# A change to a kernel

A Trainium2 kernel in raw Bass for eight cores. Each change is traced through the code before it is run; then its result is given, and at the end why.

## The inputs

The reference program's inputs, by name, type and shape, before any split over the cores:

~~~text
x: float32 [32, 100, 256]
ctx_1024: float32 [32, 361, 256]
mask_BxS2_if1: int32 [32, 361]
g_xattn: float32 [2]
g_ffn: float32 [2]
L0_xattn_Wq: float32 [256, 256]
L0_xattn_bq: float32 [256]
L0_xattn_Wk: float32 [256, 256]
L0_xattn_bk: float32 [256]
L0_xattn_Wv: float32 [256, 256]
L0_xattn_bv: float32 [256]
L0_xattn_Wo: float32 [256, 256]
L0_xattn_bo: float32 [256]
L0_ffn_w_gate: float32 [768, 256]
L0_ffn_w_up: float32 [768, 256]
L0_ffn_w_down: float32 [256, 768]
L1_xattn_wq: float32 [256, 256]
L1_xattn_wk: float32 [256, 256]
L1_xattn_wv: float32 [256, 256]
L1_xattn_wo: float32 [256, 256]
L1_xattn_rel_bias: float32 [32, 16]
L1_ffn_weight: float32 [256, 256]
~~~

## The kernel

This version passes the check below. Parts that the changes do not touch are left out, as marked.

~~~python
from contextlib import ExitStack, contextmanager
import concourse.bass as bass
from concourse import mybir
F32 = mybir.dt.float32
BF16 = mybir.dt.bfloat16
F32R = mybir.dt.float32r
I32 = mybir.dt.int32
I16 = mybir.dt.int16
U16 = mybir.dt.uint16
ALU = mybir.AluOpType
ACT = mybir.ActivationFunctionType
AX_X = mybir.AxisListType.X
CORES = 8
B, T, D = 32, 100, 256
OWN = B // CORES
# ... lines 16 to 18 left out
C = D // 128
# ... lines 20 to 22 left out
G = 4
NG = B // G
GT = G * T
KC = 121
NKC = 3
PARTS = 3
# ... lines 29 to 65 left out
def stage_setup0(nc, ap, dram, keep, x_first, c_first):
    with ExitStack() as ctx:
        sb = lambda n, s, d=F32: ctx.enter_context(nc.sbuf_tensor(n, s, d))
# ... lines 69 to 92 left out
        with nc.Block() as block:
# ... lines 94 to 115 left out
            def _(dve):
# ... lines 117 to 121 left out
                for n, w in enumerate(raw):
                    dve.wait_ge(high_ready, n + 1)
                    dve.scalar_tensor_tensor(out=keep[w][1][:, :, :], in0=raw[w][:, :, :],
                                             scalar=DK ** -0.5 if w == "wq" else 1.0, in1=keep[w][0][:, :, :],
                                             op0=ALU.mult, op1=ALU.subtract).then_inc(built, 1)
# ... lines 127 to 130 left out
            def _(pool):
                nc.gpsimd.memset(keep["neg_half"][:, :], -0.5).then_inc(built, 1)
# ... lines 133 to 153 left out
def quantise_weights(pool, w4, k, scaled, chain):
# ... lines 155 to 165 left out
    elif step == 1:
        done = pool.tensor_scalar(q, q, ROUND, ROUND, ALU.add, ALU.subtract)
# ... lines 168 to 172 left out
def stage_attn0(nc, ap, dram, keep, w4, ffw, w_gate, xnT, x_first, c_first, c_parts):
# ... lines 174 to 189 left out
    with ExitStack() as ctx:
        sb = lambda n, s, d=F32: ctx.enter_context(nc.sbuf_tensor("b_" + n, s, d))
# ... lines 192 to 198 left out
        st0, mv0, ve0, rstd0 = sb("st0", [T, G, 6]), sb("mv0", [T, G, 2]), sb("ve0", [T, G]), sb("rstd0", [T, G])
# ... lines 200 to 202 left out
        kp, qp = ring("kp", 2, [128, PARTS, C, GT], BF16), ring("qp", 2, [128, PARTS, C, GT], BF16)
# ... lines 204 to 223 left out
        (piece_mm, hi_ready, rest_ready, mid_ready, lo_ready, v_ready, turned, stats0, aggr0, var_eps0, rstd0_ready, xn0_ready,
         w_loaded, ones) = [sem(n) for n in (
             "piece_mm", "hi", "rest", "mid", "lo", "v", "turned", "stats0", "aggr0", "var_eps0", "rstd0", "xn0", "w_loaded",
# ... lines 227 to 275 left out
        with nc.Block() as block:
            @block.sync
            def _(sp):
# ... lines 279 to 313 left out
                def piece(j):
# ... lines 315 to 334 left out
                    if i == K1 + 1 and g > 0:
                        sp.wait_ge(lo_ready, 2 * g)
                        store_parts("q0", qp, g - 1, q_stored)
# ... lines 338 to 551 left out
            def _(act):
# ... lines 553 to 561 left out
                def normalise(g):
                    act.wait_ge(rstd0_ready, g + 1)
                    wait_from_one(act, piece_mm, PIECES * (g - 1) + X1 + 1)
                    for b in range(G):
                        nc.scalar.activation(xn0[:, b, :], x[g % XSLOTS][:, b, :], ACT.Identity, bias=off0[:, b:b + 1],
                                             scale=rstd0[:, b:b + 1]).then_inc(xn0_ready, 1)
                def piece(j):
                    g, i = divmod(j, PIECES)
                    if i == K0 and 0 < g <= NG:
                        middle(g - 1, qp, qrest, 1)
# ... lines 572 to 596 left out
                    elif i in (Q0, Q1):
                        high(j, qp, i - Q0, "bq", q_stored)
# ... lines 599 to 661 left out
            def _(dve):
                def c_below(g):
                    dve.wait_ge(c_high, g + 1)
                    dve.tensor_tensor(c_parts[1], c[g % 2][:, :, :, :].rearrange("p c b n -> p c (b n)"), c_parts[0],
                                      ALU.subtract).then_inc(c_low, 1)
# ... lines 667 to 674 left out
                def below(j, parts, m, bias, rest, n):
# ... lines 676 to 678 left out
                    dve.scalar_tensor_tensor(out=rest[:, m, :], in0=bank(j)[:, 0:GT], scalar=keep[bias][:, m:m + 1],
                                             in1=parts[g % 2][:, 0, m, :], op0=ALU.add, op1=ALU.subtract)\
                        .then_inc(rest_ready, 1)
                def normalise(g, i):
# ... lines 683 to 687 left out
                    elif i == 2:
                        dve.wait_ge(stats0, G * (g + 1))
                        wait_from_one(dve, xn0_ready, G * g)
                        wait_from_one(dve, rstd0_ready, g)
# ... lines 692 to 694 left out
                        dve.tensor_scalar(ve0[:, :], mv0[:, :, 1], EPS, None, ALU.add).then_inc(var_eps0, 1)
                def piece(j):
                    if j >= OWN_FIRST:
                        n, i = divmod(j - OWN_FIRST, OWN_PIECES)
                        if i in (OK0, OK1):
                            dve.wait_ge(hi_ready, 4 * NG + 2 * n + i - OK0 + 1)
                            dve.wait_ge(lo_ready, 2 * NG + n)
                            dve.tensor_tensor(krest[:, i - OK0, 0:S], bank(j)[:, 0:S], kp[n % 2][:, 0, i - OK0, 0:S],
                                              ALU.subtract).then_inc(rest_ready, 1)
# ... lines 704 to 713 left out
                    if i in (K0, K1):
                        below(j, kp, i - K0, "bk", krest, 0)
# ... lines 716 to 725 left out
                    elif i in (X0, X1):
                        dve.wait_ge(turned, sum(BY_ACT(n) for n in range(j + 1)))
                        dve.tensor_tensor(xT[1][:, i - X0, :], bank(j)[:, 0:GT], xT[0][:, i - X0, :], ALU.subtract)\
                            .then_inc(x_low, 1)
                    elif i in (Q0, Q1):
                        below(j, qp, i - Q0, "bq", qrest, 1)
# ... lines 732 to 740 left out
                def greatest(t, h):
# ... lines 742 to 751 left out
                    dve.scalar_tensor_tensor(out=minus[:, STACK + HALF:ROWS], in0=top, scalar=-1.0,
                                             in1=minus[:, STACK:STACK + HALF], op0=ALU.mult, op1=ALU.subtract).then_inc(minus_ready, 1)
# ... lines 754 to 760 left out
                for t in range(B + 2):
# ... lines 762 to 797 left out
                    if tail:
                        dve.wait_ge(onT_ready, t)
                        wait_from_one(dve, xnT_ready, t - 1)
                        dve.tensor_tensor(onT[1][:, :, :], M_[:, 0:C * T].rearrange("p (c n) -> p c n", c=C), onT[0][:, :, :],
                                          ALU.subtract).then_inc(onT_low, 1)
# ... lines 803 to 808 left out
                    if t == B - 1:
                        dve.wait_ge(w_high, 1)
                        dve.tensor_tensor(w_gate[1][:, :], ffw["w_gate"][:, :], w_gate[0][:, :], ALU.subtract)\
                            .then_inc(w_low, 1)
            @block.gpsimd
            def _(pool):
                def turn_variance(g):
                    pool.wait_ge(var_eps0, g + 1)
                    wait_from_one(pool, xn0_ready, G * g)
                    pool.tensor_tensor(rstd0[:, :], ve0[:, :], keep["neg_half"][0:T, 0:G], ALU.pow).then_inc(pow0, 1)
                    pool.wait_ge(pow0, g + 1)
                    pool.tensor_tensor(off0[:, :], mv0[:, :, 0], rstd0[:, :], ALU.mult).then_inc(times0, 1)
                    pool.wait_ge(times0, g + 1)
                    pool.tensor_scalar(off0[:, :], off0[:, :], -1.0, None, ALU.mult).then_inc(rstd0_ready, 1)
# ... lines 823 to 830 left out
                def lowest(g, parts, rest, n):
                    pool.wait_ge(mid_ready, 2 * g + n + 1)
                    pool.tensor_tensor(parts[g % 2][:, 2, :, :], rest[:, :, :], parts[g % 2][:, 1, :, :], ALU.subtract)\
                        .then_inc(lo_ready, 1)
                def piece(j):
                    g, i = divmod(j, PIECES)
                    if j >= OWN_FIRST and (j - OWN_FIRST) % OWN_PIECES == OV1:
                        n = (j - OWN_FIRST) // OWN_PIECES
                        pool.wait_ge(mid_ready, 2 * NG + n + 1)
                        pool.tensor_tensor(kp[n % 2][:, 2, :, 0:S], krest[:, :, 0:S], kp[n % 2][:, 1, :, 0:S], ALU.subtract)\
                            .then_inc(lo_ready, 1)
                    if i == K1 and 0 < g <= NG:
                        lowest(g - 1, qp, qrest, 1)
# ... lines 844 to 854 left out
                for t in range(B + 2):
                    if t > 1:
                        pool.wait_ge(var_eps, t - 1)
                        wait_from_one(pool, xn_ready, t - 2)
                        pool.tensor_tensor(rstd[:, :], ve[:, :], keep["neg_half"][0:T, 0:1], ALU.pow).then_inc(pow1, 1)
# ... lines 860 to 875 left out
def stage_ffn(nc, ap, dram, keep, ffw, w_gate, xnT, up, gate, o_own, sc, late, early, early_loaded):
    with ExitStack() as ctx:
        sb = lambda n, s, d=F32: ctx.enter_context(nc.sbuf_tensor("c_" + n, s, d))
# ... lines 879 to 911 left out
        turn = lambda k: k % 3
        size_by_act = lambda k: k % 3 == 0
        with nc.Block() as block:
            @block.sync
            def _(sp):
# ... lines 917 to 920 left out
                sp.dma_start(early["wf"], ap["wf"].rearrange("(c p) n -> p c n", p=128)).then_inc(early_loaded["wf"], 16)
# ... lines 922 to 929 left out
            def _(pool):
                def split_again(t):
# ... lines 932 to 934 left out
                    pool.tensor_tensor(xq[t % 2][1][:, :, :], x(t), xq[t % 2][0][:, :, :], ALU.subtract).then_inc(xq_again, 1)
# ... lines 936 to 940 left out
                pool.tensor_tensor(w_gate[1][:, :], ffw["w_down"][:, :], w_gate[0][:, :], ALU.subtract).then_inc(down_low, 1)
                pool.wait_ge(both_scaled, 1)
                for k in range(CH):
                    if turn(k) == BY_POOL:
# ... lines 945 to 971 left out
            def _(act):
# ... lines 973 to 1010 left out
                for k in range(CH):
                    wait_from_one(act, o_ready, k - RING + 1)
                    nc.scalar.activation(go[k % RING], chunk(gate, k), ACT.Copy, scale=sc["inv"][:, 3:4]).then_inc(go_ready, 1)
                    if turn(k) == BY_ACT:
                        nc.scalar.activation(uo[k % RING], chunk(up, k), ACT.Copy, scale=sc["inv"][:, 2:3]).then_inc(uo_act, 1)
            @block.vector
            def _(dve):
# ... lines 1018 to 1033 left out
                def integers(t):
# ... lines 1035 to 1043 left out
                    dve.tensor_scalar(rows, rows, ROUND, None, ALU.subtract).then_inc(xi_ready, 1)
                def low(t):
                    dve.wait_ge(x_high, t + 1)
                    dve.tensor_tensor(xq[t % 2][1][:, :, :], x(group(0, t)), xq[t % 2][0][:, :, :], ALU.subtract)\
# ... lines 1048 to 1078 left out
                for t in range(NG):
# ... lines 1080 to 1083 left out
                    if t == 1:
                        dve.wait_ge(w_high, 1)
                        dve.tensor_tensor(w_up[1][:, :], ffw["w_up"][:, :], w_up[0][:, :], ALU.subtract).then_inc(w_low, 1)
# ... lines 1087 to 1114 left out
                for k in range(CH):
                    wait_from_one(dve, o_ready, k - RING + 1)
                    if turn(k) == BY_DVE:
                        dve.tensor_scalar(uo[k % RING], chunk(up, k), sc["inv"][:, 2:3], None, ALU.mult).then_inc(uo_dve, 1)
                    dve.wait_ge((uo_dve, uo_pool, uo_act)[turn(k)], k // 3 + 1)
# ... lines 1120 to 1131 left out
def stage_own(nc, ap, out, dram, keep, ffw, w_down, o_own, sc, early, early_loaded, stored):
# ... lines 1133 to 1135 left out
    with ExitStack() as ctx:
        sb = lambda n, s, d=F32: ctx.enter_context(nc.sbuf_tensor("h_" + n, s, d))
# ... lines 1138 to 1143 left out
        wq, wf, x1, bias, below = early["wq"], early["wf"], early["x1"], early["bias"], place("w_gate", 0)
        w1 = {"wo1": place("w_up", 0), "sign": sb("sign", [128, C, D])}
# ... lines 1146 to 1161 left out
        st0, mv0, ve0, rstd0 = sb("st0", [T, 1, 6]), sb("mv0", [T, 1, 2]), sb("ve0", [T, 1]), sb("rstd0", [T, 1])
        q32, qp = sb("q32", [128, C, T]), slots("qp", [128, PARTS, C, T], BF16)
# ... lines 1164 to 1168 left out
        x1_loaded, w_loaded, wf_loaded, bias_loaded = [early_loaded[n] for n in ("x1", "wq", "wf", "bias")]
        (wo_loaded, above, signed, o_ready0, oq_high, oq_ready,
         w_high, w_low, y_mm0, x2_ready, stats0, aggr0, var_eps0, rstd0_ready, rows_ready, rowsT_mm, r_high, r_ready, q_mm,
         q32_ready, q_hi, q_rest, q_mid, q_lo) = [sem(n) for n in (
             "wo_loaded", "above", "signed",
             "o0", "oq_high", "oq", "w_high", "w_low", "y_mm0", "x2", "stats0", "aggr0", "var_eps0", "rstd0", "rows", "rowsT_mm",
             "r_high", "r", "q_mm", "q32", "q_hi", "q_rest", "q_mid", "q_lo")]
# ... lines 1176 to 1186 left out
            return rest * t + (sum(n not in ON_PE for n in range(i)) if i >= 0 else
                               -sum(n not in ON_PE for n in range(2 * NP + i, 2 * NP)))
        QUARTER = H // 4
        def select(copy, u, part, done):
            heads = slice(QUARTER * part, QUARTER * (part + 1))
            copy(ks[u][STACK:ROWS, heads, :], keep["select"][STACK:ROWS, heads].rearrange("p (h n) -> p h n", n=1)
                 .to_broadcast([2 * HALF, QUARTER, S])).then_inc(done, 1)
        def back(u, k, n):
            return (u - n) % SLOTS, k + (u - n) // SLOTS
        with nc.Block() as block:
            @block.sync
            def _(sp):
                def load_v(t):
                    sp.dma_start(va[t][:, 0:2, :, :].rearrange("p a h d -> p a (h d)"),
                                 dram["v1"][t, 0:2 * KC, :].rearrange("(a p) n -> p a n", p=KC)).then_inc(v_loaded[t], 16)
                    sp.dma_start(va[t][0:S - 2 * KC, 2, :, :].rearrange("p h d -> p (h d)"),
                                 dram["v1"][t, 2 * KC:S, :]).then_inc(v_loaded[t], 16)
                load_stack(sp, ks[0], dram["k1"], K_ORDER, 0, loaded[0])
                sp.dma_start(w1["wo1"][:, :, :], ap["wo1"].rearrange("(c p) n -> p c n", p=128)).then_inc(wo_loaded, 16)
                load_v(0)
                load_stack(sp, ks[1], dram["k1"], K_ORDER, 1, loaded[1])
                def store_q(t):
                    sp.wait_ge(q_lo, t + 1)
                    sp.dma_start(dram["q1"][t].rearrange("a (m p) n -> p a m n", p=128), qp[t][:, :, :, :])\
                        .then_inc(q_stored[t], 16)
                def load_q(t):
                    sp.wait_ge(q_stored[t], 16)
                    load_stack(sp, qs[t], dram["q1"], Q_ORDER, t, loaded[t])
                store_q(0)
                store_q(1)
                load_q(0)
                load_q(1)
                for t in range(2, OWN):
                    store_q(t)
                    load_q(t)
                    load_stack(sp, ks[t], dram["k1"], K_ORDER, t, loaded[t])
                    load_v(t - 1)
                load_v(OWN - 1)
                for t in range(OWN):
                    sp.wait_ge(x4_ready, t + 1)
                    sp.dma_start(out[t, :, :], x4[t][:, :]).then_inc(stored[t], 16)
                for t in range(OWN):
                    sp.wait_ge(stored[t], 16)
            @block.tensor
            def _(pe):
                def down(t):
                    pe.wait_ge(oq_ready, t + 1)
                    wait_from_one(pe, x2_ready, t - 1)
                    split_product(nc, Y[t % 2], [lambda c, a=a: oq[t % 2][a][:, c, :] for a in range(2)],
                                  [lambda c, a=a: w_down[a][:, c * D:(c + 1) * D] for a in range(2)], FC).then_inc(y_mm0, 1)
                def turn(t):
                    pe.wait_ge(rows_ready, t + 1)
                    wait_from_one(pe, r_ready, t - 1)
                    for c in range(C):
                        last = transpose(nc, XT[t % 2][:, c, :], rows[:, c * 128:(c + 1) * 128], keep["ident"][0:T, 0:T])
                    last.then_inc(rowsT_mm, 1)
                def queries(t):
                    pe.wait_ge(w_low, 1)
                    pe.wait_ge(r_ready, t + 1)
                    wait_from_one(pe, q32_ready, t)
                    for m in range(C):
                        last = split_product(
# ... lines 1249 to 1261 stand in the diff
                        pe.wait_ge(loaded[u], 16 * NSTACK * (k + 1))
                    wait_from_one(pe, top_ready, n - 1)
                    nc.tensor.matmul(SC[j % 2][:, 0:S], qs[u][0:STACK, HALF * h + j, :], ks[u][0:STACK, HALF * h + j, :],
                                     start=True, stop=True).then_inc(s_mm, 1)
                def turn_minus(t, h):
                    pe.wait_ge(minus_ready, 2 * t + h + 1)
                    nc.tensor.matmul(OP[0:ROWS, 4 * T:5 * T], minus[:, :], keep["ones_ident"][0:T, :],
                                     start=True, stop=True, skip_group_check=True)\
                        .then_inc(m_mm, 1)
                def shifted(t, u, h, i):
                    n = 2 * NP * t + NP * h + i
                    if i == 0:
                        pe.wait_ge(m_ready, 2 * t + h + 1)
                    pair = NP * h + i
                    if (pair - 2) % (2 * NP) in ON_PE:
                        wait_from_one(pe, p_ready, n - 1)
                    else:
                        wait_from_one(pe, added, pairs_added(t, pair - 1))
                    for a in range(2):
                        head = HALF * h + 2 * i + a
                        if pair in ON_PE:
                            pe.wait_ge(bias_low, ON_PE.index(pair) + 1)
                            for low, part in enumerate(bias2):
                                nc.tensor.matmul(ST[i % 2][0:KC, a, 0:NKC * T], ident_r[:, :],
                                                 part[:, 2 * ON_PE.index(pair) + a, :], start=not low, stop=False,
                                                 skip_group_check=True)
                        for c in range(NKC):
                            rows = min(KC, S - c * KC)
                            last = nc.tensor.matmul(ST[i % 2][0:rows, a, c * T:(c + 1) * T],
                                                    ks[u][:, head, c * KC:c * KC + rows], qs[u][:, head, :],
                                                    start=pair not in ON_PE, stop=True, skip_group_check=True)
                    last.then_inc(st_mm, 1)
                def weighted_v(t, u, k, g, minus_read):
                    pe.wait_ge(m_ready, minus_read)
                    pe.wait_ge(p_ready, 2 * NP * t + 2 * g + 2)
                    if g == 0:
                        pe.wait_ge(v_loaded[u], 2 * 16 * (k + 1))
                        wait_from_one(pe, o_ready, t)
                    for c in range(NKC):
                        rows = min(KC, S - c * KC)
                        for j in range(4):
                            last = nc.tensor.matmul(OP[32 * j:32 * j + DV, g * T:(g + 1) * T],
                                                    va[u][0:rows, c, 4 * g + j, :],
                                                    p[(2 * g + j // 2) % NP][0:rows, j % 2, c * T:(c + 1) * T],
                                                    start=(c == 0), stop=(c == NKC - 1), tile_position=(0, 32 * j),
                                                    skip_group_check=True)
                    last.then_inc(pv_mm, 1)
                def turn_o(t):
                    pe.wait_ge(o_ready, t + 1)
                    wait_from_one(pe, x4_ready, t)
                    for g in range(4):
                        last = transpose(nc, M_[0:T, g * 128:(g + 1) * 128], o_sb[:, g * T:(g + 1) * T],
                                         keep["ident"][:, :])
                    last.then_inc(oT_mm, 1)
                def turn_rows(src, ready, t, done):
                    pe.wait_ge(ready, t + 1)
                    for c in range(C):
                        last = transpose(nc, M_[:, c * T:(c + 1) * T], src[:, c * 128:(c + 1) * 128],
                                         keep["ident"][0:T, 0:T])
                    last.then_inc(done, 1)
                def product(lhs, ready, w, t, done):
                    pe.wait_ge(ready, t + 1)
# ... lines 1324 to 1326 left out
                def step(t, u, k, main=True, ahead=True, tail=True, behind=True):
                    after = (t + 1, (u + 1) % SLOTS, k + (u + 1) // SLOTS)
                    for i in range(2 * NP):
# ... lines 1330 to 1340 left out
                        elif main and ahead:
                            if t == 0:
                                pe.wait_ge(selected1, 4)
                            else:
                                pe.wait_ge(selected, 4 if t == 1 else 6)
                            if t == SLOTS - 2:
                                pe.wait_ge(selected3, 2)
                            shifted(*after[0:2], 0, 0)
                        if i == 0 and behind:
                            pe.wait_ge(signed, 1)
                            product(xnT, xnT_ready, w1["sign"], t - 2, f_mm)
                        if i == 1 and tail:
                            weighted_v(t - 1, *back(u, k, 1), 3, 2 * t + (1 if main else 0))
                        if i == 3 and main:
                            weighted_v(t, u, k, 0, 2 * t + 2)
                        if i == 3 and tail:
                            turn_rows(on, on_ready, t - 1, onT_mm)
                        if i == 4 and tail:
                            pe.wait_ge(wo_loaded, 16)
                            product(onT, onT_ready, w1["wo1"], t - 1, y_mm)
                        if i == 5 and main:
                            weighted_v(t, u, k, 1, 2 * t + 2)
                            if ahead:
                                turn_minus(t + 1, 0)
                        if i == 7 and main:
                            weighted_v(t, u, k, 2, 2 * t + (3 if ahead else 2))
                        if i == 7 and tail:
                            turn_rows(xn, xn_ready, t - 1, xnT_mm)
                for j in range(HALF):
                    scores(0, 0, 0, 0, j)
                pe.wait_ge(zeroed, 4)
                turn_minus(0, 0)
                for j in range(HALF):
                    scores(0, 0, 0, 1, j)
                pe.wait_ge(selected0, 4)
                shifted(0, 0, 0, 0)
                for t in range(4):
                    step(t, t, 0, ahead=t < OWN - 1, tail=t > 0, behind=t > 1)
                for t in range(4, OWN + 2):
                    step(t, t % SLOTS, t // SLOTS, main=t < OWN, ahead=t < OWN - 1, tail=t <= OWN)
            @block.scalar
            def _(act):
                def quantise(t):
                    wait_from_one(act, oq_ready, t - 1)
                    nc.scalar.activation(o[t % 2][:, :, :], o_own[:, :, T * t:T * (t + 1)], ACT.Copy, scale=sc["inv"][:, 4:5])\
                        .then_inc(o_ready0, 1)
                    act.wait_ge(o_ready0, t + 1)
                    wait_from_one(act, y_mm0, t - 1)
                    nc.scalar.copy(oq[t % 2][0][:, :, :], o[t % 2][:, :, :]).then_inc(oq_high, 1)
                def rows_high(t):
                    act.wait_ge(rowsT_mm, t + 1)
                    wait_from_one(act, q_mm, t - 1)
                    nc.scalar.copy(r[t % 2][0][:, :, :], XT[t % 2]).then_inc(r_high, 1)
                def query_parts(t):
                    act.wait_ge(q_mm, t + 1)
                    wait_from_one(act, q_lo, t)
                    nc.scalar.copy(q32[:, :, :], QP).then_inc(q32_ready, 1)
                    act.wait_ge(q32_ready, t + 1)
                    nc.scalar.copy(qp[t][:, 0, :, :], q32[:, :, :]).then_inc(q_hi, 1)
                    act.wait_ge(q_rest, t + 1)
                    nc.scalar.copy(qp[t][:, 1, :, :], q32[:, :, :]).then_inc(q_mid, 1)
                quantise(0)
# ... lines 1403 to 1415 stand in the diff
                    act.wait_ge(m_mm, 2 * t + h + 1)
                    nc.scalar.copy(qs[u][STACK:ROWS, HALF * h:HALF * (h + 1), :],
                                   OP[STACK:ROWS, 4 * T:5 * T].rearrange("p (a n) -> p a n", a=1)
                                   .to_broadcast([2 * HALF, HALF, T])).then_inc(m_ready, 1)
                def turned_out(dst, mm, t, ready):
                    act.wait_ge(mm, t + 1)
                    nc.scalar.copy(dst[:, :, :], M_[:, 0:C * T].rearrange("p (c n) -> p c n", c=C)).then_inc(ready, 1)
                def step(t, u, k, main=True, ahead=True, tail=True):
                    for i in range(2 * NP):
                        if t == 0 and i % 2 == 0:
                            select(nc.scalar.copy, 1, i // 2, selected1)
                        if t == 1 and i in (0, 2):
                            select(nc.scalar.copy, SLOTS - 1, 2 + i // 2, selected3)
                        if i == 1 and tail:
                            act.wait_ge(pv_mm, 4 * t)
                            nc.scalar.copy(o_sb[:, :], OP[:, 0:4 * T]).then_inc(o_ready, 1)
                        if i == 2 and main:
                            place_minus(t, u, 1)
                        if i == 6 and main and ahead:
                            place_minus(t + 1, (u + 1) % SLOTS, 0)
                        if main and i in ON_PE:
                            act.wait_ge(st_mm, 2 * NP * t + i + 1)
                            wait_from_one(act, pv_mm, 4 * t + i // 2 - 1)
                            nc.scalar.activation(p[i % NP][:, :, :], ST[i % 2][0:KC, :, 0:NKC * T], ACT.Exp)\
                                .then_inc(p_ready, 1)
                        elif main:
                            act.wait_ge(added, pairs_added(t, i + 1))
                            nc.scalar.activation(p[i % NP][:, :, :], p[i % NP][:, :, :], ACT.Exp).then_inc(p_ready, 1)
                        if i == 3 and tail:
                            turned_out(onT, onT_mm, t - 1, onT_ready)
                        if i == 7 and tail:
                            turned_out(xnT, xnT_mm, t - 1, xnT_ready)
                place_minus(0, 0, 0)
                act.wait_ge(bias_loaded, 16 * len(BIAS_ROWS))
                nc.scalar.copy(ident_r[:, :], keep["ident"][0:KC, 0:KC]).then_inc(bias_high, 1)
                for n, pair in enumerate(ON_PE):
                    nc.scalar.copy(by_chunk(bias2[0][:, 2 * n:2 * n + 2, :]), turned(2 * pair, 2)).then_inc(bias_high, 1)
                for t in range(OWN + 1):
                    step(t, t % SLOTS, t // SLOTS, main=t < OWN, ahead=t < OWN - 1, tail=t > 0)
            @block.vector
            def _(dve):
                def oq_low(t):
                    dve.wait_ge(oq_high, t + 1)
                    dve.tensor_tensor(oq[t % 2][1][:, :, :], o[t % 2][:, :, :], oq[t % 2][0][:, :, :], ALU.subtract)\
                        .then_inc(oq_ready, 1)
                def finish(t):
                    dve.wait_ge(y_mm0, t + 1)
                    dve.scalar_tensor_tensor(out=x2[t][:, :], in0=Y[t % 2], scalar=sc["unit"][0:T, 2:3],
                                             in1=x1[:, t, :], op0=ALU.mult, op1=ALU.add).then_inc(x2_ready, 1)
                    dve.wait_ge(x2_ready, t + 1)
                    layernorm_stats(dve, lambda b: x2[t][:, :], 1, st0, mv0, ve0, (stats0, aggr0, var_eps0, go), t)
                def normalise(t):
                    dve.wait_ge(rstd0_ready, t + 1)
                    wait_from_one(dve, rowsT_mm, t)
                    dve.tensor_scalar(rows[:, :], x2[t][:, :], mv0[:, 0, 0:1], rstd0[:, 0:1], ALU.subtract, ALU.mult)\
                        .then_inc(rows_ready, 1)
                def rows_low(t):
                    dve.wait_ge(r_high, t + 1)
                    dve.tensor_tensor(r[t % 2][1][:, :, :], XT[t % 2], r[t % 2][0][:, :, :], ALU.subtract).then_inc(r_ready, 1)
# ... lines 1475 to 1506 stand in the diff
                    dve.wait_ge(s_mm, n + 1)
                    dve.sem_inc(go, 1)
                    dve.tensor_tensor_reduce(biased[j % 2][:, :], SC[j % 2][:, 0:S], bias[0:T, HALF * h + j, 0:S], 1.0, -3.0e38,
                                             ALU.add, ALU.max, top[h][:, j:j + 1]).then_inc(top_ready, 1)
                def minus_high(t, h):
                    n = 2 * t + h
                    dve.wait_ge(top_ready, HALF * (n + 1))
                    wait_from_one(dve, m_mm, n)
                    dve.tensor_scalar(minus[:, STACK:STACK + HALF], top[h][:, :], -1.0, None, ALU.mult).then_inc(high_ready, 1)
                def minus_low(t, h):
                    dve.wait_ge(high_ready, 2 * t + h + 1)
                    dve.scalar_tensor_tensor(out=minus[:, STACK + HALF:ROWS], in0=top[h][:, :], scalar=-1.0,
                                             in1=minus[:, STACK:STACK + HALF], op0=ALU.mult, op1=ALU.subtract).then_inc(minus_ready, 1)
                def add_bias(t, h, i):
                    n = 2 * t + h
                    dve.wait_ge(st_mm, NP * n + i + 1)
                    wait_from_one(dve, pv_mm, 2 * (n - 1) + i // 2 + 1)
                    dve.tensor_tensor(by_chunk(p[i][:, :, :]), by_chunk(ST[i % 2][0:KC, :, 0:NKC * T]),
                                      turned(HALF * h + 2 * i, 2), ALU.add).then_inc(added, 1)
                def step(t, u, k, main=True, ahead=True, tail=True, behind=True):
                    oT = M_[0:T, :].rearrange("p (h d) -> p h d", d=32)
                    for i in range(2 * NP):
                        h = i // NP
                        if main and ahead:
                            greatest(t + 1, h, 2 * (i % NP))
                        if i == 0 and main:
                            minus_low(t, 1)
                        if i == 1 and behind:
                            v, uses = back(u, k, 2)
                            dve.wait_ge(f_mm, t - 1)
                            dve.scalar_tensor_tensor(out=x4[v][:, :], in0=M_[0:T, 0:D], scalar=keep["gates"][0:T, 3:4],
                                                     in1=x3[:, :], op0=ALU.mult, op1=ALU.add).then_inc(x4_ready, 1)
                        if i == 3 and tail:
                            dve.wait_ge(oT_mm, t)
                            dve.reciprocal(rsum[:, :], oT[:, :, DK]).then_inc(rsum_ready, 1)
                        if i == 4 and main and ahead:
                            minus_low(t + 1, 0)
                        if i == 5 and tail:
                            v, uses = back(u, k, 1)
                            dve.wait_ge(y_mm, t)
                            dve.scalar_tensor_tensor(out=x3[:, :], in0=M_[0:T, 0:D], scalar=keep["gates"][0:T, 1:2],
                                                     in1=x2[v][:, :], op0=ALU.mult, op1=ALU.add).then_inc(x3_ready, 1)
                        if i == 6 and tail:
                            dve.wait_ge(aggr, t)
                            dve.tensor_scalar(ve[:, :], mv[:, :, 1], EPS, None, ALU.add).then_inc(var_eps, 1)
                        if main and ahead:
                            greatest(t + 1, h, 2 * (i % NP) + 1)
                        if i == 3 and tail:
                            dve.wait_ge(rsum_ready, t)
                            dve.tensor_tensor(on[:, :].rearrange("p (h d) -> p h d", h=H), oT[:, :, 0:DK],
                                              rsum[:, :].rearrange("p (h n) -> p h n", n=1).to_broadcast([T, H, DK]),
                                              ALU.mult).then_inc(on_ready, 1)
                        if i == 5 and tail:
                            dve.wait_ge(x3_ready, t)
                            dve.bn_stats(st[:, 0, :], x3[:, :]).then_inc(stats, 1)
                        if main and i not in ON_PE:
                            add_bias(t, h, i % NP)
                        if i == 5 and tail:
                            dve.wait_ge(stats, t)
                            dve.sem_inc(go, 1)
                            dve.bn_aggr(mv[:, 0, :], st[:, 0, :]).then_inc(aggr, 1)
                        if i == 6 and tail:
                            dve.wait_ge(rstd_ready, t)
                            dve.tensor_scalar(xn[:, :], x3[:, :], mv[:, 0, 0:1], rstd[:, 0:1],
                                              ALU.subtract, ALU.mult).then_inc(xn_ready, 1)
                        if i % NP == NP - 1 and main and ahead:
                            minus_high(t + 1, h)
                for h in range(2):
                    for j in range(HALF):
                        greatest(0, h, j)
                    minus_high(0, h)
                    if h == 0:
                        minus_low(0, 0)
                for n, pair in enumerate(ON_PE):
                    dve.wait_ge(bias_high, n + 2)
                    dve.tensor_tensor(by_chunk(bias2[1][:, 2 * n:2 * n + 2, :]), turned(2 * pair, 2),
                                      by_chunk(bias2[0][:, 2 * n:2 * n + 2, :]), ALU.subtract).then_inc(bias_low, 1)
                for t in range(OWN + 2):
# ... lines 1585 to 1599 stand in the diff
                        pool.wait_ge(selected, 4 * (u - 2) + part + 1)
                def rsqrt(t):
                    pool.wait_ge(var_eps, t + 1)
                    pool.tensor_tensor(rstd[:, :], ve[:, :], keep["neg_half"][0:T, 0:1], ALU.pow).then_inc(rstd_ready, 1)
                for t in range(OWN):
                    rsqrt(t)
def program(nc, ap, out):
    dram = {n: nc.dram_tensor("scratch_" + n, s, d).ap() for n, s, d in (
        ("mask_row", (B, T), BF16),
        ("q0", (NG, PARTS, D, GT), BF16), ("k0", (NG, PARTS, D, GT), BF16),
        ("k1", (OWN, PARTS, D, S), BF16), ("v1", (OWN, S, H * DV), F32),
        ("line", (H, LINE), F32),
        ("q1", (OWN, PARTS, D, T), BF16),
        ("x1", (OWN, T, D), F32), ("xn1T", (C, 128, B, T), F32),
    )}
    out_stored = [nc.alloc_semaphore(name=f"out_stored{u}") for u in range(4)]
    with ExitStack() as ctx:
        sb = lambda n, s, d=F32: ctx.enter_context(nc.sbuf_tensor(n, s, d))
        keep = {"ident": sb("ident", [128, 128]), "ones_ident": sb("ones_ident", [T + 1, T], BF16),
                "select": sb("select", [STACK + 2 * HALF, H]),
                "neg_half": sb("neg_half", [128, 4]), "gates": sb("gates", [128, 4]), "absmax": sb("absmax", [128, B])}
        with ExitStack() as ffn:
            sbf = lambda n, s, d=F32: ffn.enter_context(nc.sbuf_tensor(n, s, d))
            sc = {"stat": sbf("stat", [128, 2, NG]), "stat2": sbf("stat2", [128, FC // 2 * NG]), "unit": sbf("unit", [128, 3]),
                  "part": sbf("part", [128, 5]), "max": sbf("max", [128, 5]), "scale": sbf("scale", [128, 5]),
                  "inv": sbf("inv", [128, 5])}
            ffw = {n: sbf("t_" + n, [128, FC * D]) for n in ("w_down", "w_gate", "w_up")}
            w_gate = [sbf(f"w_gate_{part}", [128, FC * D], F32R) for part in ("high", "low")]
            rowsT = sbf("xnT", [128, G, C, T])
            xnT = [rowsT[:, u, :, :] for u in range(G)]
            with ExitStack() as first:
                sb0 = lambda n, s, d=F32: first.enter_context(nc.sbuf_tensor(n, s, d))
                keep0 = {"mask": sb0("mask_i", [B, T], I32), "causal_rows": sb0("causal_rows", [T, T], BF16),
                         "causal_rhs": sb0("causal_rhs", [T + 1, 4, T], BF16),
                         "line": sb0("line", [H, LINE]),
                         "bq": sb0("bq_sb", [128, C]), "bk": sb0("bk_sb", [128, C]),
                         "bv": sb0("bv_sb", [T, D]), "bo": sb0("bo_sb", [T, D])}
                keep0.update((w, [sb0(f"{w}_{part}", [128, C, D], F32R) for part in ("high", "low")]) for w in ("wv", "wq", "wo"))
                spare = lambda a, n, m: [t[:, a:a + n * m].rearrange("p (c n) -> p c n", c=n) for t in w_gate]
                keep0["wk"], c_parts = spare(C * GT, C, D), spare(0, C, GT)
                keep0.update(keep)
                names = ("w_gate", "w_up", "w_down")
                w4 = {"names": names, "q": {n: sb0("q_" + n, [128, FC * D]) for n in names},
                      "scale": {n: sb0("scale_" + n, [128, FC * D // BL]) for n in names},
                      "inv": {n: sb0("inv_" + n, [128, FC * D // BL]) for n in names}}
                x_first, c_first = sb0("x_first", [T, G, D]), sb0("c_first", [128, C, G, T])
                stage_setup0(nc, ap, dram, keep0, x_first, c_first)
                stage_attn0(nc, ap, dram, keep0, w4, ffw, w_gate, xnT, x_first, c_first, c_parts)
            o_own = sbf("o_own", [128, FC, GT])
            late = sbf("late", [128, 4 * C * GT + 2 * FC * D], F32R)
            x1 = ffw["w_down"][0:T, C * D:(C + OWN) * D].rearrange("p (t n) -> p t n", t=OWN)
            wq = ffw["w_down"][:, 0:C * D].rearrange("p (c n) -> p c n", c=C)
            wf = rowsT[:, :, :, :].rearrange("p b c n -> p (b c n)")[:, 0:C * D].rearrange("p (c n) -> p c n", c=C)
            bias = late[0:KC, 0:H * NKC * KC].bitcast(F32).rearrange("p (h n) -> p h n", h=H)
            early = {"x1": x1, "wq": wq, "wf": wf, "bias": bias}
            early_loaded = {n: nc.alloc_semaphore(name="early_" + n) for n in early}
            with nc.sbuf_tensor("up", [128, FC, B * T], F32) as up, nc.sbuf_tensor("gate", [128, FC, B * T], F32) as gate:
                stage_ffn(nc, ap, dram, keep, ffw, w_gate, xnT, up, gate, o_own, sc, late, early, early_loaded)
            stage_own(nc, ap, out, dram, keep, ffw, w_gate, o_own, sc, early, early_loaded, out_stored)
def host_arrays(i):
    import numpy as np
    rows = lambda w: np.ascontiguousarray(w)
    tiles = lambda w: rows(w.reshape(-1, 128, w.shape[1]).transpose(1, 0, 2).reshape(128, -1))
# ... lines 1663 to 1674 left out
    a["wf"] = rows(i["L1_ffn_weight"].T)
# ... lines 1676 to 1703 left out
~~~

## The check

Each version is built for the chip and then run in the instruction-level simulator with its race detector on. The run must end, and the outputs must be finite and agree with the reference within bounds. A version can fail by a data race, a semaphore race, a deadlock, NaN or inf, wrong values, a read of memory that it has not written, or a refusal by the build. The simulator fills memory that was never written with NaN and refuses most reads of bytes that still belong to an earlier tile. The race detector takes semaphore waits and drains, with what follows from them, as order. Queue order serves between TensorE's matmuls and transposes, except in the row-tile case below; on another engine it does not order a compute instruction's write after an earlier compute instruction's read, whatever the distance. It also counts as data races, when nothing orders them, two engines on one PSUM bank and 32-partition quadrant, reads included; two matmuls from different row tiles of one tiling mode into one bank and quadrant; and two Pool instructions in which different Q7 cores both read or both write the same 16 partitions, the cores being counted from each operand's start partition. A wait on an engine's compute instruction covers its earlier compute instructions. Most reads of SBUF or PSUM bytes last written under another tensor's name are refused, padding included.

## Change 1, to the kernel above

~~~diff
--- before.py
+++ after.py
@@ -1249,13 +1249,12 @@
                             nc, QP[:, m, :], [lambda c, a=a: wq2[a][:, c, m * 128:(m + 1) * 128] for a in range(2)],
                             [lambda c, a=a: r[t % 2][a][:, c, :] for a in range(2)], C)
                     last.then_inc(q_mm, 1)
-                for t in range(OWN + 2):
-                    if t < OWN:
-                        down(t)
-                    if 0 < t <= OWN:
-                        turn(t - 1)
-                    if t > 1:
-                        queries(t - 2)
+                down(0)
+                for t in range(OWN):
+                    if t + 1 < OWN:
+                        down(t + 1)
+                    turn(t)
+                    queries(t)
                 def scores(t, u, k, h, j):
                     n = 2 * HALF * t + HALF * h + j
                     if j == 0 and h == 0:
@@ -1403,13 +1402,12 @@
                 quantise(1)
                 act.wait_ge(w_loaded, 16)
                 nc.scalar.copy(wq2[0][:, :, :], wq[:, :, :]).then_inc(w_high, 1)
-                for t in range(OWN + 2):
-                    if 0 < t <= OWN:
-                        rows_high(t - 1)
-                    if t < OWN - 2:
-                        quantise(t + 2)
-                    if t > 1:
-                        query_parts(t - 2)
+                quantise(2)
+                for t in range(OWN):
+                    rows_high(t)
+                    if t + 3 < OWN:
+                        quantise(t + 3)
+                    query_parts(t)
                 for part in range(4):
                     select(nc.scalar.copy, 0, part, selected0)
                 def place_minus(t, u, h):
@@ -1475,32 +1473,33 @@
                 def query_rest(t):
                     dve.wait_ge(q_hi, t + 1)
                     dve.tensor_tensor(q32[:, :, :], q32[:, :, :], qp[t][:, 0, :, :], ALU.subtract).then_inc(q_rest, 1)
+                dve.wait_ge(wf_loaded, 16)
+                dve.tensor_scalar(below[:, :, :], wf[:, :, :], 0.0, None, ALU.is_lt).then_inc(above, 1)
+                dve.tensor_scalar(w1["sign"][:, :, :], wf[:, :, :], 0.0, None, ALU.is_gt).then_inc(above, 1)
+                dve.wait_ge(above, 2)
+                dve.tensor_tensor(w1["sign"][:, :, :], w1["sign"][:, :, :], below[:, :, :], ALU.subtract).then_inc(signed, 1)
                 oq_low(0)
                 dve.memset(OP[:, :], 0.0).then_inc(zeroed, 1)
                 dve.memset(minus[:, 0:STACK], 0.0).then_inc(zeroed, 1)
                 oq_low(1)
                 dve.wait_ge(x1_loaded, 16)
-                for t in range(OWN + 2):
+                for t in range(OWN + 1):
+                    if t > 1:
+                        query_rest(t - 2)
+                    if t > 0:
+                        rows_low(t - 1)
                     if t < OWN:
                         finish(t)
                     if t == 0:
                         dve.wait_ge(w_high, 1)
                         dve.tensor_tensor(wq2[1][:, :, :], wq[:, :, :], wq2[0][:, :, :], ALU.subtract).then_inc(w_low, 1)
-                    if 0 < t <= OWN:
-                        rows_low(t - 1)
                     if t < OWN:
                         normalise(t)
                     if t < OWN - 2:
                         oq_low(t + 2)
-                    if t > 1:
-                        query_rest(t - 2)
+                query_rest(OWN - 1)
                 for u in range(2):
                     dve.memset(ST[u][96:KC, :, (NKC - 1) * T:NKC * T], 0.0).then_inc(zeroed, 1)
-                dve.wait_ge(wf_loaded, 16)
-                dve.tensor_scalar(below[:, :, :], wf[:, :, :], 0.0, None, ALU.is_lt).then_inc(above, 1)
-                dve.tensor_scalar(w1["sign"][:, :, :], wf[:, :, :], 0.0, None, ALU.is_gt).then_inc(above, 1)
-                dve.wait_ge(above, 2)
-                dve.tensor_tensor(w1["sign"][:, :, :], w1["sign"][:, :, :], below[:, :, :], ALU.subtract).then_inc(signed, 1)
                 dve.wait_ge(bias_loaded, 16 * len(BIAS_ROWS))
                 def greatest(t, h, j):
                     n = 2 * HALF * t + HALF * h + j
@@ -1585,15 +1584,16 @@
                     step(t, t % SLOTS, t // SLOTS, main=t < OWN, ahead=t < OWN - 1, tail=0 < t <= OWN, behind=t > 1)
             @block.gpsimd
             def _(pool):
-                for t in range(OWN + 2):
-                    if t < OWN:
-                        pool.wait_ge(var_eps0, t + 1)
-                        pool.tensor_tensor(rstd0[:, :], ve0[:, :], keep["neg_half"][0:T, 0:1], ALU.pow).then_inc(rstd0_ready, 1)
-                    if t > 1:
-                        pool.wait_ge(q_mid, t - 1)
-                        pool.tensor_tensor(qp[t - 2][:, 2, :, :], q32[:, :, :], qp[t - 2][:, 1, :, :], ALU.subtract)\
-                            .then_inc(q_lo, 1)
-                        pool.wait_ge(q_lo, t - 1)
+                def inverse_root(t):
+                    pool.wait_ge(var_eps0, t + 1)
+                    pool.tensor_tensor(rstd0[:, :], ve0[:, :], keep["neg_half"][0:T, 0:1], ALU.pow).then_inc(rstd0_ready, 1)
+                inverse_root(0)
+                for t in range(OWN):
+                    if t + 1 < OWN:
+                        inverse_root(t + 1)
+                    pool.wait_ge(q_mid, t + 1)
+                    pool.tensor_tensor(qp[t][:, 2, :, :], q32[:, :, :], qp[t][:, 1, :, :], ALU.subtract).then_inc(q_lo, 1)
+                    pool.wait_ge(q_lo, t + 1)
                 for u in range(2, SLOTS):
                     for part in range(4 if u < SLOTS - 1 else 2):
                         select(pool.tensor_copy, u, part, selected)
~~~

### Trace

1. The diff in order.
- PE: the loop becomes down(0), then down(t+1), turn(t), queries(t). It touches Y, XT, QP, y_mm0, rowsT_mm and q_mm.
- ACT: quantise(2) is written ahead of the loop, then rows_high(t), quantise(t+3), query_parts(t). It touches o, oq, r, q32 and qp.
- DVE: the sign block (below, w1["sign"], above, signed) moves to the front. The loop becomes query_rest(t-2), rows_low(t-1), finish(t), normalise(t), oq_low(t+2), with query_rest(3) last.
- Pool: inverse_root(0), then inverse_root(t+1) and the lowest part for t. It touches rstd0, qp and q_lo.
No new tensor or semaphore appears. OWN = 32/8 = 4.

2. Does the start run? PE down(0) waits oq_ready 1, which oq_low(0) gives. ACT quantise(2) waits oq_ready 1 and y_mm0 1, and nothing in down(0) depends on ACT beyond quantise(0). DVE's first wait, `wf_loaded, 16`, is on a DMA issued in stage_ffn, before this block. DVE t=0: finish(0) needs y_mm0 1; w_low needs w_high 1, issued before quantise(2); normalise(0) needs rstd0_ready 1, from inverse_root(0) after var_eps0 1; oq_low(2) needs oq_high 3, from quantise(2). The start has no cycle.

3. First full trip. PE down(1) needs oq_ready 2. turn(0) needs rows_ready 1, and ACT rows_high(0) needs rowsT_mm 1. DVE t=1: rows_low(0) gets r_high 1 and gives r_ready 1, so queries(0) raises q_mm to 1. finish(1) has y_mm0 2. normalise(1) needs rstd0_ready 2: inverse_root(1) stands ahead of Pool's q_mid wait, so it is reached. oq_low(3) needs oq_high 4: quantise(3) stands ahead of query_parts(0) on ACT and needs only oq_ready 2 and y_mm0 2. That closes the trip.

4. Middle trip. ACT query_parts(0) stops at q_rest 1 until DVE t=2 issues query_rest(0), which is that trip's first call and needs q_hi 1. ACT then frees q_mid 1 and goes to rows_high(1), needing rowsT_mm 2: PE has down(2) (oq_ready 3, x2_ready 1) and turn(1) (rows_ready 2), both supplied by earlier DVE work. rows_low(1) follows. finish(2) needs y_mm0 3. normalise(2) needs rstd0_ready 3; Pool reaches inverse_root(2) after q_mid 1 and q_lo 1, both available. Its rowsT_mm 2 comes from turn(1). Could rows_low(1) precede what ACT needs? No: query_rest(0) is ahead of it.

5. Last trips. DVE t=3: query_rest(1) needs q_hi 2, from queries(1) with r_ready 2 and q32_ready 1; query_parts(1) also wants q_lo 1. rows_low(2) needs r_high 3, from turn(2) after down(3) with oq_ready 4 and x2_ready 2. finish(3) needs y_mm0 4; normalise(3) needs rstd0_ready 4, and Pool passes q_mid 2 first, which query_rest(1) released. DVE t=4: query_rest(2) needs q_hi 3, then rows_low(3), r_high 4. Finally query_rest(3) needs q_hi 4, from queries(3) with r_ready 4. Pool's last trip has no inverse_root and waits q_mid 4. All loops end; four increments each of q_lo, r_ready and x2_ready match the waits.

6. Are the two-slot buffers reused too soon? Each slot has a wait.

7. Single buffers. Pool's inverse_root(1) overwrites rstd0, read by normalise(0): var_eps0 2 comes from a later DVE instruction, and a wait covers the earlier ones. DVE's finish(1) overwrites ve0 after normalise(0) saw rstd0_ready 1. mv0 and st0 are DVE reads then DVE writes, where queue order does not serve: `dve.wait_ge(x2_ready, t + 1)` on a DVE instruction issued after normalise(0) orders them. rows is rewritten after rowsT_mm t. q32 is rewritten after q_lo t; Pool waited q_mid, so ACT's own read is done too. The in-place subtract waits q_hi, and the mid copy waits q_rest.

8. PSUM. The placements of Y, XT and QP are in left-out lines, and the Trainium skill's page on PSUM makes two engines on one bank and quadrant an error, reads included. Which pairs are newly concurrent?
- down(2) writing Y[0] can meet ACT reading QP. Before the change, queries(0) could already write QP's bank while finish(2) read Y[0], so those banks must differ.
- queries(0) writing QP against finish(1) reading Y[1]: previously queries(1) could meet finish(3) on Y[1].
- turn(1) writing XT[1] against ACT reading QP: previously turn(3) after queries(1) could do so.
- turn(t) against finish(t+1) is the old pairing.
- XT reads end before PE passes queries(t), through r_ready t+1, so down(t+2) cannot meet them. turn(2) also waits r_ready 1.
- ACT's rows_high(t) is complete before finish(t+1), since rows_low(t) stands between them.
No new bank pair arises.

9. Leaving the phase. `scores` follows queries(3), whose r_ready 4 lies after finish(3) and rows_low(3), as before. The ST memsets follow query_rest(3), whose q_hi 4 implies the QP read is done. OP's memset keeps its place between oq_low(0) and oq_low(1).

10. The moved sign block. `below` is place("w_gate", 0); w1["sign"] is its own tensor. Its inputs have wf_loaded 16, and the subtract has `above, 2`, so same-engine data is waited for. PE waits `signed` 1 much later. Could below's bytes hold something the query phase uses? The helper place and the buffers in it are left out; wq and x1 are in ffw["w_down"], wo1 is placed by "w_up", and w_down here is the separate pair w_gate_high/low. No printed line shows an overlap. The two SBUF inputs both start at partition 0.

11. Pool. The operands of inverse_root and of the lowest part start at partition 0, so in these each core keeps the same partitions. The selects still follow the q_lo 4 wait, which covers inverse_root(3). Operands and engines are unchanged.

12. Weighing: the reordered waits resolve through all four trips, and every reuse has an ordering wait. The riskiest new access is the early write of below, whose neighbours in memory are not printed; its inputs are closed by `dve.wait_ge(wf_loaded, 16)`. Among printed accesses the tightest is quantise(2) on oq[0], closed by `wait_from_one(act, y_mm0, t - 1)`. The forecast is a pass.

Verdict before the run: it passes the check (chance of passing: 85 in 100).

### Result

The version passed the check. It also gave the right result on a Trainium2 chip.

## Why change 1 passed

A near version deadlocked:

~~~text
DeadlockException: Deadlock detected!
simulate(): machine quiescent with 12 timeline(s) still parked — deadlock:
  Core 0: ACT waits for DVE, DVE waits for ACT.
  Core 0: ACT is stuck at I-9954 (TensorCopy, kernel.py:1400): h_q_rest (Sem129) is 0 and must be >= 1. DVE I-10157 (TensorTensor, kernel.py:1475) would add 1, but comes 1 instruction after I-10155, where DVE is stuck; 3 more instructions would add to it.
  Core 0: DVE is stuck at I-10155 (TensorTensor, kernel.py:1472): h_r_high (Sem124) is 1 and must be >= 2. ACT I-9956 (TensorCopy, kernel.py:1392) would add 1, but comes 1 instruction after I-9954, where ACT is stuck; 2 more instructions would add to it.
[cut]
~~~

From that version to this one:

~~~diff
--- before.py
+++ after.py
@@ -1485,8 +1485,8 @@
                 dve.wait_ge(x1_loaded, 16)
                 for t in range(OWN + 1):
+                    if t > 1:
+                        query_rest(t - 2)
                     if t > 0:
                         rows_low(t - 1)
-                    if t > 1:
-                        query_rest(t - 2)
                     if t < OWN:
                         finish(t)
~~~

ACT and DVE each wait on the other in the middle trips, so their queue orders must agree. In `query_parts(0)` ACT waits for `q_rest` 1 before its third copy, the one into `qp[t][:, 1, :, :]`, and only then reaches `rows_high(1)`, which raises `r_high` to 2. At t=2 DVE issues `query_rest(0)` first. It needs only `q_hi` 1, which ACT gives before its stop, so ACT is released. `rows_low(1)` follows and gets its `r_high` 2. The same order holds at t=3 and t=4, and `query_rest(3)` comes after the loop.

The near version put `rows_low(t - 1)` ahead of `query_rest(t - 2)`. Its message shows the circle. ACT I-9954 waits with `h_q_rest` 0 for 1, which DVE I-10157 would add. DVE is stuck one instruction earlier, at I-10155, with `h_r_high` 1 where 2 is needed. ACT I-9956 would add that, one instruction after ACT's stop. By count, the stuck pair is `query_parts(0)` and `rows_low(1)`.

The deciding rule comes from the code and the message: a wait holds everything behind it on its engine. The Trainium skill's page on PSUM likewise calls the ScalarE and VectorE queues strict FIFO. The kernel before the change also ran `rows_low(t - 1)` first, but its ACT loop put `rows_high(t - 1)` ahead of `query_parts(t - 2)`, so the orders matched there.

The trace in hindsight. The forecast was right. Step 4 decided it: ACT stops at `q_rest` 1, DVE's first call at t=2 is `query_rest(0)`, and the question whether `rows_low(1)` could come first is closed by that order. The near version's run shows exactly that failure.

Step 8 rested on left-out placements of Y, XT and QP, arguing from pairs the earlier version already allowed. Step 10 rested on the left-out helper `place` for the bytes of `below`. The result settles both doubts for the simulator's check. The chip run gave the right result too.

To carry over. When a software-pipelined loop is reordered on several engines, write out one middle trip of each queue and check that every increment another engine is stopped on is issued before this engine's own wait for something behind that stop.
